# A change to a kernel

A Trainium2 kernel in raw Bass. Each change is traced through the code before it is run; then its result is given, and at the end why.

## The inputs

From the reference program:

~~~python
kernel_name = 'mk_cond_seq_d4_seqx_r4_98c09a'
~~~

The reference program's inputs, by name, type and shape:

~~~text
x: float32 [2, 1024, 256]
cond_1024: float32 [2, 256]
L0_cond_attention_weights: float32 [256, 16]
L0_cond_temperature: float32 [1, 1, 16]
L0_cond_values: float32 [256, 16, 64]
L0_cond_operator: float32 [1024, 256]
L0_cond_ff1: float32 [512, 256]
L0_cond_ff1_bias: float32 [1, 1, 256]
L0_cond_ff2: float32 [256, 256]
L0_cond_ff2_bias: float32 [1, 1, 256]
L0_cond_ln_gamma: float32 [256]
L0_cond_ln_beta: float32 [256]
L1_cond_norm1_w: float32 [256]
L1_cond_film1_w: float32 [256, 512]
L1_cond_film1_b: float32 [512]
L1_cond_q_w: float32 [256, 256]
L1_cond_q_b: float32 [256]
L1_cond_k_w: float32 [256, 256]
L1_cond_k_b: float32 [256]
L1_cond_v_w: float32 [256, 256]
L1_cond_v_b: float32 [256]
L1_cond_proj_w: float32 [256, 256]
L1_cond_proj_b: float32 [256]
L1_cond_norm2_w: float32 [256]
L1_cond_film2_w: float32 [256, 512]
L1_cond_film2_b: float32 [512]
L1_cond_mlp_w1: float32 [256, 1024]
L1_cond_mlp_b1: float32 [1024]
L1_cond_mlp_w2: float32 [1024, 256]
L1_cond_mlp_b2: float32 [256]
L2_cond_ln_g: float32 [256]
L2_cond_ln_b: float32 [256]
L2_cond_Wg: float32 [256, 256]
L2_cond_bg: float32 [256]
L2_cond_Wb: float32 [256, 256]
L2_cond_bb: float32 [256]
L2_cond_Wqkv: float32 [768, 256]
L2_cond_bqkv: float32 [768]
L2_cond_Wp: float32 [256, 256]
L2_cond_bp: float32 [256]
L2_cond_W1: float32 [1024, 256]
L2_cond_b1: float32 [1024]
L2_cond_W2: float32 [256, 1024]
L2_cond_b2: float32 [256]
L3_cond_W_ada: float32 [256, 256]
L3_cond_b_ada: float32 [256]
L3_cond_ln1_g: float32 [256]
L3_cond_ln1_b: float32 [256]
L3_cond_Wqkv: float32 [3072, 256]
L3_cond_qn_g: float32 [64]
L3_cond_qn_b: float32 [64]
L3_cond_kn_g: float32 [64]
L3_cond_kn_b: float32 [64]
L3_cond_Wout: float32 [256, 1024]
L3_cond_mlp_g: float32 [256]
L3_cond_mlp_b: float32 [256]
L3_cond_Wgate: float32 [8, 256]
L3_cond_fc1s: float32 [8, 1024, 256]
L3_cond_b1s: float32 [8, 1024]
L3_cond_fc2s: float32 [8, 256, 1024]
L3_cond_b2s: float32 [8, 256]
~~~

## The kernel

This version passes the check below. Parts that the changes do not touch are left out, as marked.

~~~python
from contextlib import ExitStack
import concourse.bass as bass
from concourse import mybir
F32 = mybir.dt.float32
BF16 = mybir.dt.bfloat16
F32R = mybir.dt.float32r
U32 = mybir.dt.uint32
I32 = mybir.dt.int32
ALU = mybir.AluOpType
ACT = mybir.ActivationFunctionType
AX = mybir.AxisListType
P = 128
B, S, D = 2, 1024, 256
T = B * S // P
TB = S // P
KF = D // P
C = 512
NC = B * S // C
TC = C // P
H = 16
# ... lines 21 to 23 left out
CT = CAP // P
class Semaphores:
    def __init__(self, nc):
        self.nc, self.held = nc, []
    def sem(self, name):
        self.held.append(self.nc.alloc_semaphore(name=name))
        return self.held[-1]
# ... lines 31 to 37 left out
    def __init__(self, nc, sems, name):
        self.nc, self.sems, self.name, self.ctx = nc, sems, name, ExitStack()
# ... lines 40 to 44 left out
    def sb(self, name, shape, dt=F32):
        return self.ctx.enter_context(self.nc.sbuf_tensor(f"{self.name}_{name}", shape, dt))
    def ps(self, name, shape=(P, C), dt=F32):
        return self.ctx.enter_context(self.nc.psum_tensor(f"{self.name}_{name}", list(shape), dt))
    def sem(self, name):
        return self.sems.sem(f"{self.name}_{name}")
# ... lines 51 to 54 left out
    def __init__(self, s, g, w, banks):
        self.g, self.w, self.banks, M = g, w, banks, self.M
        self.fw = [s.sb(f"film_w{i}", [P, KF, 2 * D]) for i in range(2)]
        self.fb = [s.sb(f"film_b{i}", [P, M]) for i in range(2)]
        self.nw = [s.sb(f"film_n{i}", [P, KF]) for i in range(2)]
        self.raw = s.sb("film_raw", [P, 2, M, B])
        self.loaded, self.summed, self.read, self.made = (s.sem(f"film_{n}") for n in ("loaded", "summed", "read", "made"))
    def sp_load(self, sp):
        w = self.w
        for kf in range(KF):
# ... lines 65 to 88 left out
                dve.tensor_scalar(g["gain"][:, i, k, :], raw[:, i, k, :], 1.0, nw[i][:, k:k + 1],
                                  ALU.add, ALU.mult).then_inc(self.made, 1)
                dve.tensor_copy(g["shift"][:, i, k, :], raw[:, i, KF + k, :]).then_inc(self.made, 1)
# ... lines 92 to 94 left out
    HD = 64
    def __init__(self, s, g, w2, w3, film, banks):
        self.g, self.w2, self.w3, self.film, self.banks = g, w2, w3, film, banks
# ... lines 98 to 107 left out
        self.steps = 0
    def sp_load(self, sp):
        g, w2, w3 = self.g, self.w2, self.w3
        for t_, src in ((self.wgT, w2["WgT"]), (self.wbT, w2["WbT"]), (self.waT, w3["WadaT"])):
            sp.dma_start(t_[:, :, :], src.rearrange("(k p) n -> p k n", p=P)).then_inc(self.loaded, 16)
        for t_, src in ((self.lg, w2["lng"]), (self.lb, w2["lnb"]), (self.bg, w2["bg"]), (self.bb, w2["bb"]),
                        (self.ba, w3["bada"]), (self.l1b, w3["l1b"]), (self.l1g, w3["l1g"])):
            sp.dma_start(t_[:, :], columns(src), allow_slow_non_contiguous=True).then_inc(self.loaded, 16)
        for t_, src in ((self.rlg, w2["lng"]), (self.rlb, w2["lnb"]), (self.rbg, w2["bg"]), (self.rbb, w2["bb"])):
# ... lines 117 to 121 left out
        for t_, src in ((g["mlpg"], w3["mlpg"]), (g["mlpb"], w3["mlpb"])):
# ... lines 123 to 152 left out
    def step(self, dve, ins):
        self.steps += 1
        ins.then_inc(self.step_, 1)
        dve.wait_ge(self.step_, self.steps)
# ... lines 157 to 167 left out
            self.step(dve, dve.tensor_scalar(g["shift3"][:, k, :], colb[:, (2 * KF + k) * B:(2 * KF + k + 1) * B],
                                             self.ba[:, k:k + 1], self.l1b[:, k:k + 1], ALU.add, ALU.add))
        dve.tensor_copy(g["gain3"][:, :, :], self.l1g[:, :].unsqueeze(2).broadcast_to([P, KF, B])).then_inc(self.read, 1)
# ... lines 171 to 190 left out
class CentredWeights:
    HD = 64
    NQ = 3 * H * 64
    def __init__(self, s, g, w):
        self.g, self.w = g, w
        self.raw = s.sb("centre_raw", [P, self.NQ])
        self.tree, self.mean = s.sb("centre_tree", [P, 2 * H, self.HD // 2]), s.sb("centre_mean", [P, 2 * H])
        self.sums = 0
        self.loaded, self.kept, self.totals, self.means, self.centred, self.rounded, self.rest = (
            s.sem(f"centre_{n}") for n in ("loaded", "kept", "totals", "means", "centred", "rounded", "rest"))
# ... lines 201 to 214 left out
        qk = self.raw[:, 0:2 * H * self.HD].rearrange("p (n d) -> p n d", d=self.HD)
        src, n = qk, self.HD // 2
# ... lines 217 to 233 left out
def layer0(nc, sems, g, x, w, w1, w2, w3, nt):
    EPS_ATT, EPS_LN = 1e-30, 1e-6
    FT = H * 64 // P
    with Stage(nc, sems, "l0") as s:
        X, xT = g["X"], g["xT"]
        aw = s.sb("aw", [P, KF, H])
        val = [s.sb(f"val_{n}", [P, KF, H * 64], F32R) for n in ("hi", "lo")]
        op = [s.sb(f"op_{n}", [P, FT, D], F32R) for n in ("hi", "lo")]
        ff1 = s.sb("ff1", [P, 2 * KF, D])
        ff1o = [s.sb(f"ff1o_{n}", [P, KF, D], F32R) for n in ("hi", "lo")]
        ff2 = s.sb("ff2", [P, KF, D])
        temp = s.sb("temp", [H, 1])
# ... lines 246 to 249 left out
        cp = [s.sb(f"csum_{n}", [P, KF, C], F32R) for n in ("hi", "lo")]
# ... lines 251 to 258 left out
        ap = [s.sb(f"aT_{n}", [P, 3, C], F32R) for n in ("hi", "lo")]
        oT = s.sb("oT", [P, KF, C])
        oTp = [s.sb(f"oT_{n}", [P, KF, C], F32R) for n in ("hi", "lo")]
# ... lines 262 to 264 left out
        st, mv, rstd = s.sb("st", [P, T, 6]), s.sb("mv", [P, T, 2]), s.sb("rstd", [P, T])
# ... lines 266 to 270 left out
        later = LaterGains(s, g, w2, w3, film, bank[6:8])
# ... lines 272 to 279 left out
        ahead, madei, xturned, xcopied, xcopied_a = (s.sem(n) for n in ("l1_weights", "ident_made", "x_turned", "x_copied", "x_copied_odd"))
        xloaded = [s.sem(f"x_loaded{c}") for c in range(NC)]
        scores = [bank[n] for n in (0, 1, 6, 7)]
        ident = g["ident"]
# ... lines 284 to 451 left out
            def score(c):
                pe.wait_ge(xcopied, c + 1)
                pe.wait_ge(xcopied_a, c + 1)
                for kf in range(KF):
                    mm = pe.matmul(scores[c][0:H, :], aw[:, kf, :], xT[:, kf, c * C:(c + 1) * C],
                                   start=kf == 0, stop=kf == KF - 1)
                mm.then_inc(atts, 1)
# ... lines 459 to 547 left out
        def _(dve):
            n_ch = [0]
            def step(ins):
                n_ch[0] += 1
                ins.then_inc(ch, 1)
                dve.wait_ge(ch, n_ch[0])
# ... lines 554 to 581 left out
            PIECES = 4
# ... lines 583 to 625 left out
            for c in range(NC):
# ... lines 627 to 661 left out
                for t in range(TC):
# ... lines 663 to 665 left out
                    to = X if c == NC - 1 else res
                    dve.tensor_tensor(to[:, tt, :], bank[4 + t // 2][:, (t % 2) * D:(t % 2 + 1) * D], res[:, tt, :],
# ... lines 668 to 678 stand in the diff
    OWN = 0
    def __init__(self, s, X, gain, shift, ident, banks, eps, mean=True, bufs=2, name="norm"):
        self.X, self.gain, self.shift, self.ident, self.banks = X, gain, shift, ident, banks
        self.eps, self.mean, self.bufs = eps, mean, bufs
        self.st, self.mv = s.sb(f"{name}_st", [P, T, 6]), s.sb(f"{name}_mv", [P, T, 2])
        self.rstd, self.sq = s.sb(f"{name}_rstd", [P, T]), s.sb(f"{name}_sq", [P, T])
        self.xn = s.sb(f"{name}_xn", [P, 2 * TC, D])
        self.out = s.sb(f"{name}_out", [P, bufs, KF, C])
        self.chain, self.inverse, self.root = s.sem(f"{name}_chain"), s.sem(f"{name}_inverse"), s.sem(f"{name}_root")
        self.normed, self.turned, self.ready = s.sem(f"{name}_normed"), s.sem(f"{name}_turned"), s.sem(f"{name}_ready")
        self.steps = 0
    def slot(self, c, t):
        return self.xn[:, (c % 2) * TC + t, :]
    def step(self, dve, ins):
        self.steps += 1
        ins.then_inc(self.chain, 1)
        dve.wait_ge(self.chain, self.steps)
    def dve_stats(self, dve, c):
        ts = slice(c * TC, (c + 1) * TC)
# ... lines 698 to 715 left out
    def act_root(self, act, c):
        act.wait_ge(self.inverse, c + 1 - self.OWN)
        ts = slice(c * TC, (c + 1) * TC)
        act.activation(self.rstd[:, ts], self.rstd[:, ts], ACT.Sqrt).then_inc(self.root, 1)
# ... lines 720 to 736 left out
        for kf in range(KF):
# ... lines 738 to 743 left out
        for kf in range(KF):
# ... lines 745 to 751 left out
    def __init__(self, sems, carry, X, eps, mean, name):
        self.X, self.eps, self.mean, self.bufs, self.steps = X, eps, mean, 2, 0
        at = self.SMALL
        self.xnA = carry[:, self.FIRST].rearrange("p (t d) -> p t d", d=D)
        self.st = carry[:, at:at + 6 * T].rearrange("p (t n) -> p t n", n=6)
        self.mv = carry[:, at + 6 * T:at + 8 * T].rearrange("p (t n) -> p t n", n=2)
        self.rstd, self.sq = carry[:, at + 8 * T:at + 9 * T], carry[:, at + 9 * T:at + 10 * T]
        self.chain, self.inverse, self.root, self.normed, self.turned, self.ready = (sems.sem(f"{name}_{n}") for n in (
            "chain", "inverse", "root", "normed", "turned", "ready"))
    def attach(self, s, gain, shift, ident, banks):
        self.gain, self.shift, self.ident, self.banks = gain, shift, ident, banks
        self.xnB = s.sb("norm_xn", [P, TC, D])
        self.out = s.sb("norm_out", [P, self.bufs, KF, C])
        return self
    def slot(self, c, t):
        return (self.xnB if c % 2 else self.xnA)[:, t, :]
# ... lines 768 to 772 left out
def layer1_qkv(nc, sems, g, w, norm):
    with Stage(nc, sems, "l1qkv") as s:
        full, vf = s.sb("qk", [P, 2 * KF, C]), s.sb("v", [P, TC, D])
        X = g["X"]
        wq, wk, wv = (g[f"l1_{n}"] for n in ("qw", "kw", "vw"))
        st, mv, rstd = s.sb("l0_st", [P, TC, 6]), s.sb("l0_mv", [P, TC, 2]), s.sb("l0_rstd", [P, TC])
# ... lines 779 to 782 left out
        nt = norm.attach(s, g["gain"][:, 0], g["shift"][:, 0], g["ident"], bank[0:2])
        chain0, inverse0, root0, gained0, done0 = (s.sem(f"l0_{n}") for n in ("chain", "inverse", "root", "gained", "done"))
        loaded, scaled, qks, qkc, vs, vc, qkh, qkl, vh, vl = (s.sem(n) for n in (
            "loaded", "bias_scaled", "qk_sum", "qk_copied", "v_sum", "v_copied", "qk_hi", "qk_lo", "v_hi", "v_lo"))
# ... lines 787 to 901 left out
        X, qp, kp, vp, ident = g["X"], g["qp"], g["kp"], g["vp"], g["ident"]
        wp, bp = s.sb("wp", [P, KF, D]), g["l1_bp"]
        prob = s.sb("prob", [P, 2, S])
        pT = [s.sb(f"pT_{n}", [P, 2, TB, C], F32R) for n in ("hi", "lo")]
        oT = g["l1_oT"]
        nmax, total, inv = (s.sb(n, [P, T]) for n in ("nmax", "total", "inv"))
        score = [s.ps(f"score{i}", (P, S)) for i in range(2)]
        ring = [s.ps(f"ring{i}") for i in range(2)]
        ob = [s.ps(f"out{i}") for i in range(KF)]
        (loaded, xbs, scores, maxes, exps, filled, his, emptied, outs, outc, inverse) = (s.sem(n) for n in (
            "loaded", "bias_added", "scores", "maxes", "exps", "ring_filled", "turned_hi", "ring_emptied", "out_sum",
            "out_copied", "inverse"))
        ahead = s.sem("mlp_weights")
# ... lines 915 to 1049 left out
def layer1_mlp(nc, sems, g, w, w2nd, norm, nxt):
    F = 4 * D // P
    with Stage(nc, sems, "l1mlp") as s:
        X = g["X"]
# ... lines 1054 to 1057 left out
        yp = [s.sb(f"y_{n}", [P, 2, F, C], F32R) for n in ("hi", "lo")]
        w1p = [s.sb(f"w1_{n}", [P, KF, 4 * D], F32R) for n in ("hi", "lo")]
        w2p = [s.sb(f"w2_{n}", [P, F, D], F32R) for n in ("hi", "lo")]
        xp = [s.sb(f"x_{n}", [P, 2, KF, C], F32R) for n in ("hi", "lo")]
        bank = [s.ps(f"bank{i}") for i in range(8)]
        nt = norm.attach(s, g["gain"][:, 1], g["shift"][:, 1], g["ident"], bank[0:2])
# ... lines 1064 to 1216 left out
    LAG = 3
    N = B * H
# ... lines 1219 to 1254 left out
        def store(n):
            sp.wait_ge(self.ocopied, n + 1)
            for c in range(2):
                sp.dma_start(self.out[n, :, c * C:(c + 1) * C],
                             self.osb[c * self.hd:(c + 1) * self.hd, n % 2, :]).then_inc(self.stored[n % 2], 16)
# ... lines 1260 to 1277 left out
        def score(g):
            n, t = divmod(g, TB)
            u = n % 2
            if t == 0:
                self.need(pe, self.loaded[u], (n // 2 + u) * 16 * self.LOADS)
            self.need(pe, self.exps, g - 1)
            for i, (x, y) in enumerate(PASSES):
                for c in range(2):
                    r = slice(c * self.hd, (c + 1) * self.hd)
                    mm = pe.matmul(self.score[t % 2][:, c * C:(c + 1) * C], self.Q[u][r, x, t * P:(t + 1) * P],
                                   self.K[u][r, y, :], start=i == 0, stop=i == 2)
            mm.then_inc(self.scores, 1)
# ... lines 1290 to 1373 left out
def load_pair(sp, tiles, parts, m, hd, loaded):
    (K, Q), (q, k) = tiles, parts
    for h in range(2):
        n, r = 2 * m + h, 64 * h
        sp.dma_start(Q[r:r + 2 * hd, :].bitcast(F32), q[n, :, :, :].rearrange("p d s -> (p d) s")).then_inc(loaded, 16)
        sp.dma_start(K[r + hd:r + 3 * hd, :].bitcast(F32), k[n, :, :, :].rearrange("p d s -> (p d) s")).then_inc(loaded, 16)
        sp.dma_start(Q[r + 2 * hd:r + 3 * hd, :].bitcast(F32), q[n, 0, :, :]).then_inc(loaded, 16)
        sp.dma_start(K[r:r + hd, :].bitcast(F32), k[n, 0, :, :]).then_inc(loaded, 16)
class NarrowPairs:
    LAG = 2
    N = B * H // 2
    SLOTS = 4
    EARLY = 2
    LOADS = 8
# ... lines 1388 to 1394 stand in the diff
        self.Q = self.Q + [s.sb("Q3", [P, S], F32R)]
        self.vs = s.sb("vs", [P, self.SLOTS, 2, TB, self.mw])
# ... lines 1397 to 1405 left out
        self.stored = [s.sem(f"stored{i}") for i in range(2)]
        (self.constants, self.staged, self.rowsums, self.maxes, self.high, self.split, self.turned, self.shifted,
         self.scores, self.exps, self.mixed, self.ocopied) = (s.sem(n) for n in (
# ... lines 1409 to 1414 stand in the diff
    def there(self, m):
# ... lines 1416 to 1421 stand in the diff
        def load(m):
            u = m % self.SLOTS
            self.need(sp, self.scores, 4 * TB * (m - self.SLOTS + 1))
            load_pair(sp, (self.K[u], self.Q[u]), (self.q, self.k), m, hd, self.loaded[u])
        def store(m):
            o = m % 2
            sp.wait_ge(self.ocopied, m + 1)
            for h in range(2):
                for c in range(2):
                    r = self.mw * (2 * h + c)
                    sp.dma_start(self.out[2 * m + h, :, c * C:(c + 1) * C], self.osb[r:r + hd, o, :]).then_inc(self.stored[o], 16)
            sp.dma_start(self.sums[2 * m:2 * m + 2, :].rearrange("a (c w) -> (a c) w", w=C),
                         self.osb[hd:P:self.mw, o, :]).then_inc(self.stored[o], 16)
        def place_shift(m):
            u = m % self.SLOTS
            sp.wait_ge(self.turned, m + 1)
            for h in range(2):
                for q in range(4):
# ... lines 1440 to 1445 stand in the diff
        for m in self.TURNS:
            if m == 3:
                self.side.sp_load(sp, 1)
                self.side.sp_load_rest(sp)
# ... lines 1450 to 1467 left out
        for u in range(2):
            sp.wait_ge(self.stored[u], 16 * self.STORES * self.N // 2)
    def pe_program(self, pe):
        def row(m, t, h, c):
            u, r = m % self.SLOTS, 64 * h
# ... lines 1473 to 1478 stand in the diff
            if c == 1:
                mm.then_inc(self.rowsums, 1)
        def ahead_of_scores(t, h, c):
# ... lines 1482 to 1491 stand in the diff
                      self.Q[u][r:r + self.SPLIT + 2, c * C:(c + 1) * C], start=True, stop=True).then_inc(self.scores, 1)
        def mix(m, k, part):
            g = TB * m + k
            if part == 0:
# ... lines 1496 to 1507 left out
        for m in self.TURNS:
            for k in range(TB):
                mr, tr = self.ahead(m, k)
                for phase in range(2):
                    for c in range(2):
# ... lines 1513 to 1530 stand in the diff
                mr, tr = self.ahead(m, k)
                if m == self.N - 3 and k == 2:
                    self.first.dve_inverse(dve, 0)
                if not self.there(mr):
# ... lines 1535 to 1540 left out
                if tr == TB - 1:
# ... lines 1542 to 1544 left out
                    parts = self.parts_nm[:, :].rearrange("p (h a t) -> p h a t", h=2, a=2)
# ... lines 1546 to 1551 left out
        temp = self.side.raw[:, 0:TC * D].rearrange("p (t d) -> p t d", d=D)
        temps = [lambda t: self.tokens.nt.slot(0, t), lambda t: temp[:, t, :]]
        for c in range(NC // B):
            self.first.dve_divide(dve, c)
        dve.wait_ge(self.first.xbs, T)
        for c in range(NC // B):
# ... lines 1558 to 1564 stand in the diff
    def act_program(self, act):
        def ocopy(m):
# ... lines 1567 to 1584 stand in the diff
    def pool_program(self, pool):
        for u in range(self.SLOTS):
            pool.memset(self.vs[:, u, :, :, :], 1.0 / self.vscale).then_inc(self.constants, 1)
        for m in range(self.N):
# ... lines 1589 to 1594 left out
            for h in range(2):
                ins = pool.tensor_copy(self.vs[:, m % self.SLOTS, h, :, 0:self.hd], self.V[:, 2 * m + h, :, :])
# ... lines 1597 to 1599 left out
def layer2_qkv(nc, sems, g, w, norm):
    HD = D // H
    with Stage(nc, sems, "l2qkv") as s:
        X, V, wT = g["X"], g["V2"], g["w2qkvT"]
        wv_ = wT[:, :].rearrange("p (k m c) -> p k c m", k=KF, c=3)
        bc, br = g["bc2"], g["br2"]
        full = s.sb("full", [P, 2, 4, C])
        hi, lo = s.sb("hi", [P, 2, 4, C], F32R), s.sb("lo", [P, 2, 4, C], F32R)
        ones, early = s.sem("k_ones"), s.sem("first_pairs")
        bank = [s.ps(f"bank{i}") for i in range(8)]
# ... lines 1610 to 1634 stand in the diff
            for u in range(NarrowPairs.SLOTS):
                for h in range(2):
                    pool.memset(g["l2K"][u][64 * h + 32:64 * h + 64, :].bitcast(F32), 1.0).then_inc(ones, 1)
                    pool.wait_ge(ones, 2 * u + h + 1)
        @block.scalar
        def _(act):
            nt.act_scale(act, 0)
            def qk(c):
# ... lines 1643 to 1682 left out
        def _(dve):
# ... lines 1684 to 1686 left out
            def split(c):
# ... lines 1688 to 1696 left out
                for t in range(TC):
                    dve.wait_ge(vs, c * 2 + t // 2 + 1)
                    dve.tensor_tensor(V[:, b * H:(b + 1) * H, (c * TC + t) % TB, :],
                                      bank[6 + t // 2][:, (t % 2) * D:(t % 2 + 1) * D].rearrange("p (h d) -> p h d", h=H),
                                      bv, ALU.add).then_inc(vc, 1)
            for c in range(NC):
# ... lines 1703 to 1711 stand in the diff
        def _(sp):
            heads.sp_program(sp)
# ... lines 1714 to 1725 left out
class HeadsToTokens:
    J = H * 64 // P
    PIECES, LOADS = J * D // C, 4
    def __init__(self, sems, g, out):
        self.out, self.raw, self.wT = out, g["o3T"], g["w3oT"]
        self.parts = [g["w3o_hi"], g["w3o_lo"]]
        self.loaded = [sems.sem(f"l3o_loaded{c}") for c in range(NC)]
        self.high, self.split = sems.sem("l3o_weights_hi"), sems.sem("l3o_weights_lo")
# ... lines 1734 to 1743 left out
def project_out(nc, sems, g, name, o):
    J, W = o.J, 32
# ... lines 1746 to 1849 left out
class ResultsL2:
    HD, J = D // H, KF
# ... lines 1852 to 1871 left out
    def pool_bias(self, pool):
        X = self.g["X"]
# ... lines 1874 to 1882 left out
    def dve_inverse(self, dve, b):
        sm = self.g["l2_sums"][:, b, :]
        dve.wait_ge(self.sl[b], 16)
        dve.reciprocal(sm, sm).then_inc(self.inverted[b], 1)
# ... lines 1887 to 1889 left out
    def sp_inverses(self, sp, b):
        sp.wait_ge(self.kept[b], 16)
        for c in range(b * NC // B, (b + 1) * NC // B):
# ... lines 1893 to 1895 left out
            for j in range(self.J):
                src = self.g["inverses"][b * H + j * n:b * H + (j + 1) * n, at:at + C]
                sp.dma_start(self.inv[:, c % (NC // B), j, :],
                             src.unsqueeze(1).broadcast_to([n, self.HD, C])).then_inc(self.inv_loaded[c], 16)
    def dve_divide(self, dve, c):
        dve.wait_ge(self.loaded[c], 16 * self.J)
        dve.wait_ge(self.inv_loaded[c], 16 * self.J)
        for j in range(self.J):
            o = self.piece(c, j)
            dve.tensor_tensor(o, o, self.inv[:, c % (NC // B), j, :], ALU.mult).then_inc(self.divided, 1)
# ... lines 1906 to 1912 stand in the diff
        self.rstd, self.var, self.tmp = (small[:, at + i * T:at + (i + 1) * T] for i in (8, 9, 10))
        self.outs, self.added, self.chain, self.inverse, self.root, self.scaled, self.shifted, self.done = (
            sems.sem(f"l2_{n}") for n in ("product", "added", "chain", "inverse", "root", "scaled", "shifted", "done"))
    def pe_out(self, pe, c, bank, t0, t1):
        J, wo = self.o.J, self.g["w2pT"]
        pe.wait_ge(self.o.divided, (c + 1) * J)
        for t in range(t0, t1):
            for jj in range(J):
                mm = pe.matmul(bank[:, t * D:(t + 1) * D], self.o.piece(c, jj)[:, t * P:(t + 1) * P],
                               wo[:, jj * D:(jj + 1) * D], start=jj == 0, stop=jj == J - 1)
            if t % 2 == 1:
                mm.then_inc(self.outs, 1)
    def step(self, dve, ins):
        self.steps += 1
        ins.then_inc(self.chain, 1)
        dve.wait_ge(self.chain, self.steps)
    def dve_residual(self, dve, c, bank):
        for t in range(TC):
            tt = c * TC + t
            dve.wait_ge(self.outs, tt // 2 + 1)
# ... lines 1933 to 1938 stand in the diff
        for i, t in enumerate(range(c * TC, (c + 1) * TC)):
            dve.wait_ge(self.chain, self.steps + i + 1)
# ... lines 1941 to 1956 stand in the diff
            dve.scalar_tensor_tensor(temp(t), self.X[:, tt, :], self.mv[:, tt, 0:1],
                                     self.g["rgain2"][:, tt // TB, :], ALU.subtract, ALU.mult).then_inc(self.scaled, 1)
    def pool_shift(self, pool, c):
        for t in range(c * TC, (c + 1) * TC):
# ... lines 1961 to 1985 stand in the diff
        b = c * C // S
        if c >= self.bufs:
            act.wait_ge(self.split, (c - self.bufs + 1) * KF)
# ... lines 1989 to 1993 left out
    def dve_split(self, dve, c):
        for kf in range(KF):
            dve.wait_ge(self.written, c * KF + kf + 1)
            dve.wait_ge(self.ready, c * KF + kf + 1)
            dve.tensor_tensor(self.parts[1][:, c % self.bufs, kf, :], self.out[:, c % self.bufs, kf, :],
                              self.parts[0][:, c % self.bufs, kf, :].bitcast(F32), ALU.subtract).then_inc(self.split, 1)
    def wait_split(self, eng, c):
# ... lines 2001 to 2019 stand in the diff
            "qk_sum", "qk_copied", "squared", "v_sum", "v_copied", "chain", "inverse", "root", "normed", "turned",
# ... lines 2021 to 2026 stand in the diff
            o.sp_results(sp, 1)
# ... lines 2028 to 2045 left out
        def _(pe):
            def turn(tt, i):
# ... lines 2048 to 2051 left out
                for j in range(8):
                    for h in range(2):
                        r = slice(h * P // 2, (h + 1) * P // 2)
                        mm = pe.transpose(tb[:, h * C + j * P // 2:h * C + (j + 1) * P // 2],
                                          xn[r, i * W + j * P:i * W + (j + 1) * P], ident[r, r])
                        if j == 7:
                            mm.then_inc(turned, 1)
# ... lines 2059 to 2065 stand in the diff
                    if tt >= 1 and half == 0:
                        if i < 2:
                            pe.wait_ge(squared, (tt - 1) * 2 + i + 1)
# ... lines 2069 to 2074 stand in the diff
                                           start=kf == 0 and p_ == 0, stop=kf == KF - 1 and p_ == 2)
                    if half:
# ... lines 2077 to 2094 left out
        def _(act):
# ... lines 2096 to 2101 left out
            for tt in range(T):
# ... lines 2103 to 2122 left out
                act.wait_ge(inverse, tt + 1)
                if tt == 0:
                    act.wait_ge(epsd, 1)
# ... lines 2126 to 2135 stand in the diff
        @block.vector
        def _(dve):
            n = [0]
            def step(ins):
                n[0] += 1
                ins.then_inc(ch, 1)
                dve.wait_ge(ch, n[0])
            def scaled(tt, i):
                dve.wait_ge(turned, 2 * (2 * tt + i + 1))
                if tt >= 1:
                    dve.wait_ge(los, 2 * (tt - 1) + i + 1)
# ... lines 2147 to 2157 stand in the diff
                    nt.dve_split(dve, LATER[tt])
                dve.wait_ge(squared, (tt + 1) * 2)
                dve.tensor_reduce(ss[:, u, :], sq[:, :].rearrange("p (n d) -> p n d", d=HD), AX.X, ALU.add).then_inc(inverse, 1)
                if tt >= 1:
                    scaled(tt - 1, 1)
                dve.wait_ge(root, tt + 1)
                step(dve.reciprocal(rstd[:, u, :], rstd[:, u, :]))
# ... lines 2165 to 2196 stand in the diff
                    pool.wait_ge(his, 2 * tt + i + 1)
                    pool.tensor_tensor(lo[:, i, :], full[:, i, :], hi[:, i, :].bitcast(F32), ALU.subtract).then_inc(los, 1)
class ExpertWeights:
    F = 4 * D // P
    QW = 4
    def __init__(self, nc, sems, sb, w):
        self.w = w
        F = self.F
        self.n1, self.n2 = sb("moe_n1", [P, 2, KF * 4 * D]), sb("moe_n2", [P, 2, F * D])
        self.w1T = [sb(f"moe_w1T_{n}", [P, 2, KF * 4 * D], F32R) for n in ("hi", "lo")]
        self.w2T = [sb(f"moe_w2T_{n}", [P, 2, F * D], F32R) for n in ("hi", "lo")]
        self.loaded = [[sems.sem(f"moe_w{m + 1}_loaded{i}") for i in range(2)] for m in range(2)]
        self.high = [sems.sem(f"moe_w{m + 1}_hi") for m in range(2)]
        self.split = [sems.sem(f"moe_w{m + 1}_lo") for m in range(2)]
# ... lines 2211 to 2230 left out
def layer3_experts(nc, sems, g, w, out, ew):
    VALS = 6
# ... lines 2233 to 2494 left out
            def step(ins):
                n[0] += 1
                ins.then_inc(ch, 1)
                dve.wait_ge(ch, n[0])
# ... lines 2499 to 2634 left out
def build(nc, d, out):
# ... lines 2636 to 2641 left out
    with ExitStack() as always:
        def sb(ctx, name, shape, dt=F32):
            g[name] = ctx.enter_context(nc.sbuf_tensor(name, shape, dt))
# ... lines 2645 to 2663 left out
        with ExitStack() as layer2:
# ... lines 2665 to 2689 left out
            with ExitStack() as weights3:
# ... lines 2691 to 2693 left out
                with Semaphores(nc) as sems:
                    with ExitStack() as qkv3:
                        sb(qkv3, "w3hi", [P, KF * 3 * H * 64], F32R)
                        sb(qkv3, "w3lo", [P, KF * 3 * H * 64], F32R)
                        with ExitStack() as c:
                            sb(c, "V2", [P, B * H, TB, D // H])
                            sb(c, "n4", [P, TC * D + 22 * T])
                            with ExitStack() as pairs:
# ... lines 2702 to 2704 left out
                                g["l2Q"] = [g["l2Q0"], g["l2Q1"], g["k3first"][:, :, :].rearrange("p a c -> p (a c)")]
                                layer2_qkv(nc, sems, g, w[2], norm3)
                                first = ResultsL2(sems, g, o2, w[2])
# ... lines 2708 to 2714 stand in the diff
                        sb(weights3, name, shape, dt)
                    o = HeadsToTokens(sems, g, o3)
                    heads_stage(nc, sems, g, "l3h", Heads, g["q3k3"], g["v3"], o3, 64, 1.0, lambda s: o,
# ... lines 2718 to 2739 left out
~~~

## The check

Each version is built for the chip and then run in the instruction-level simulator with its race detector on. The run must end, and the outputs must be finite and agree with the reference within bounds. A version can fail by a data race, a semaphore race, a deadlock, NaN or inf, wrong values, a read of memory that it has not written, or a refusal by the build. The simulator fills memory that was never written with NaN and refuses most reads of bytes that still belong to an earlier tile. The race detector takes semaphore waits and drains, with what follows from them, as order. Queue order serves between TensorE's matmuls and transposes, except in the row-tile case below; on another engine it does not order a compute instruction's write after an earlier compute instruction's read, whatever the distance. It also counts as data races, when nothing orders them, two engines on one PSUM bank and 32-partition quadrant, reads included; two matmuls from different row tiles of one tiling mode into one bank and quadrant; and two Pool instructions in which different Q7 cores both read or both write the same 16 partitions, the cores being counted from each operand's start partition. A wait on an engine's compute instruction covers its earlier compute instructions. Most reads of SBUF or PSUM bytes last written under another tensor's name are refused, padding included.

## Change 1, to the kernel above

~~~diff
--- before.py
+++ after.py
@@ -668,11 +668,11 @@
                                       ALU.add).then_inc(f2d, 1)
 def dve_inverse_root(dve, y, v, tmp, step, last):
     step(dve.tensor_scalar(y.bitcast(I32), v.bitcast(I32), -0.5, 1597463007.0, ALU.mult, ALU.add))
-    for i in range(4):
+    for i in range(3):
         step(dve.tensor_tensor(tmp, y, y, ALU.mult))
         step(dve.scalar_tensor_tensor(tmp, tmp, -0.5, v, ALU.mult, ALU.mult))
         ins = dve.scalar_tensor_tensor(y, tmp, 1.5, y, ALU.add, ALU.mult)
-        if i < 3:
+        if i < 2:
             step(ins)
     ins.then_inc(last, 1)
 class NormTurn:
@@ -1388,7 +1388,7 @@
     STORES = 5
     SPLIT = 48
     OUT = 5
-    def __init__(self, s, parts, V, out, ident, hd, vscale, tiles, pending):
+    def __init__(self, s, parts, V, out, ident, hd, vscale, tiles, pending, later):
         self.V, (self.out, self.sums), self.hd, self.vscale = V, out, hd, vscale
         self.mw = 32
         (self.K, self.Q), self.pending = tiles, pending
@@ -1409,6 +1409,7 @@
              "v_constants", "v_staged", "row_scores", "maxima", "maxima_hi", "maxima_lo", "maxima_turned",
              "shift_in_stack", "scores", "exps", "mixed", "out_copied"))
         self.q, self.k = parts
+        self.last_store, self.second_pair = later
     def need(self, eng, sem, value):
         if value > 0:
             eng.wait_ge(sem, value)
@@ -1416,6 +1417,8 @@
         return 0 <= m < self.N
     def ahead(self, m, k):
         return (m + 1, k + 4) if k < 4 else (m + 2, k - 4)
+    def part(self, mr, phase, i):
+        return (1 - phase, i, 2 * phase + i) if mr < self.N else (1 - i, phase, 2 * phase + i)
     TURNS = range(-2, B * H // 2 + 1)
     def sp_program(self, sp):
         hd = self.hd
@@ -1440,6 +1443,7 @@
                     r, row = 32 * q + h * 2 * TB, 64 * h + self.SPLIT
                     sp.dma_start(self.Q[u][row:row + 2, :].bitcast(F32).rearrange("a (t q w) -> a t q w", t=TB, q=4)[:, :, q, :],
                                  self.shift[r:r + 2 * TB, :]).then_inc(self.shifted, 16)
+        self.last_store(sp)
         for sem, value in self.pending:
             sp.wait_ge(sem, value)
         self.side.sp_load(sp, 0)
@@ -1473,6 +1477,8 @@
             if c == 0:
                 if t == 0:
                     self.need(pe, self.loaded[u], (m // self.SLOTS + (u >= self.EARLY)) * 16 * self.LOADS)
+                    if m == 1:
+                        pe.wait_ge(self.second_pair, 2 * 16 * self.LOADS)
                 self.need(pe, self.maxes, (TB * m + t) * 2 + h - 1)
             mm = pe.matmul(self.rowb[h][:, c * C:(c + 1) * C], self.Q[u][r:r + self.SPLIT, t * P:(t + 1) * P],
                            self.K[u][r:r + self.SPLIT, c * C:(c + 1) * C], start=True, stop=True)
@@ -1482,10 +1488,10 @@
             r = 64 * h
             pe.matmul(self.score[2 - 2 * h][:, :], self.Q[0][r:r + self.SPLIT, t * P:(t + 1) * P],
                       self.K[0][r:r + self.SPLIT, c * C:(c + 1) * C], start=True, stop=True)
-        def score(m, k, h, c):
+        def score(m, k, h, c, place):
             u, r = m % self.SLOTS, 64 * h
-            v = 4 * (TB * m + k) + 2 * (1 - h) + c
-            if k == 0 and h == 1 and c == 0:
+            v = 4 * (TB * m + k) + place
+            if k == 0 and place == 0:
                 pe.wait_ge(self.shifted, 8 * 16 * (m + 1))
             self.need(pe, self.exps, v - 2)
             pe.matmul(self.score[v % 3][:, :], self.K[u][r:r + self.SPLIT + 2, k * P:(k + 1) * P],
@@ -1513,18 +1519,19 @@
                         if self.there(mr):
                             row(mr, tr, phase, c)
                         if self.there(m):
-                            score(m, k, 1 - phase, c)
+                            score(m, k, *self.part(mr, phase, c))
                         elif m < 0 and self.there(mr):
                             ahead_of_scores(tr, 1 - phase, c)
                     mine, kk = (m, k - self.LAG) if k >= self.LAG else (m - 1, k - self.LAG + TB)
                     if self.there(mine) and (phase == 0 or 0 < kk < TB - 1):
                         mix(mine, kk, phase)
-                early = TB * (m - self.N + 2) + k - self.OUT
-                if 0 <= early < 4 * NC // B and early % 2 == 0:
-                    c, half = divmod(early // 2, 2)
-                    if half == 0:
-                        pe.wait_ge(self.maxes, 2 * TB * self.N)
-                    self.tokens.pe_out(pe, c, self.rowb[c], 2 * half, 2 * half + 2)
+                step = TB * (m - self.N + 2) + k - self.OUT
+                if step == 0:
+                    pe.wait_ge(self.maxes, 2 * TB * self.N)
+                if 0 <= step < 2:
+                    self.tokens.pe_out(pe, 0, self.rowb[0], 2 * step, 2 * step + 2)
+                elif 2 <= step < 6:
+                    self.tokens.pe_out(pe, 1, self.rowb[1], step - 2, step - 1)
     def dve_program(self, dve):
         for m in self.TURNS:
             for k in range(TB):
@@ -1558,7 +1565,7 @@
             self.tokens.dve_residual(dve, c, self.rowb[c])
             self.tokens.dve_stats(dve, c)
             self.tokens.dve_centre(dve, c, temps[c])
-            self.tokens.dve_finish(dve, c, temps[c])
+            self.tokens.dve_finish(dve, c, range(TC), temps[c])
             self.tokens.dve_normed_in(dve, c)
             if c == 0:
                 self.tokens.nt.dve_norm(dve, 0)
@@ -1567,18 +1574,22 @@
             act.wait_ge(self.mixed, TB * (m + 1))
             self.need(act, self.stored[m % 2], 16 * self.STORES * (m // 2))
             act.activation(self.osb[:, m % 2, :], self.ob[:, :], ACT.Copy).then_inc(self.ocopied, 1)
+        for sem, value in self.pending:
+            act.wait_ge(sem, value)
         for m in self.TURNS:
             for k in range(TB):
                 g = TB * m + k
-                for h in (1, 0):
-                    if h == 0 and k == self.LAG - 1 and self.there(m - 1):
+                mr, tr = self.ahead(m, k)
+                for phase in range(2):
+                    if phase == 1 and k == self.LAG - 1 and self.there(m - 1):
                         ocopy(m - 1)
                     if not self.there(m):
                         continue
-                    for c in range(2):
-                        v = 4 * g + 2 * (1 - h) + c
+                    for i in range(2):
+                        h, c, place = self.part(mr, phase, i)
+                        v = 4 * g + place
                         act.wait_ge(self.scores, v + 1)
-                        if h == 1 and c == 0:
+                        if place == 0:
                             self.need(act, self.mixed, g - 3)
                         act.activation(self.pT[:, g % 4, h, c * C:(c + 1) * C], self.score[v % 3][:, :],
                                        ACT.Exp).then_inc(self.exps, 1)
@@ -1610,25 +1621,30 @@
         nt = norm.attach(s, g["gain2"], g["shift2"], g["ident"], bank[0:2])
         sums, fulls, his, los, stored, vs, vc = (s.sem(n) for n in (
             "qk_sum", "qk_full", "qk_hi", "qk_lo", "stored", "v_sum", "v_copied"))
+        def store(sp, c):
+            b, at = c * C // S, c * C % S
+            for n in range(4):
+                qk, m = divmod(n, KF)
+                for part, (src, made) in enumerate(((hi, his), (lo, los))):
+                    sp.wait_ge(made, c * 4 + n + 1)
+                    h0 = b * H + m * (P // HD)
+                    sp.dma_start(g["q2k2"][qk][h0:h0 + P // HD, part, :, at:at + C],
+                                 src[:, c % 2, n, :].bitcast(F32)).then_inc(stored, 16)
+        g["l2_last_store"] = lambda sp: store(sp, NC - 1)
+        g["l2_second_pair"] = early
         block = s.block()
         @block.sync
         def _(sp):
             for c in range(NC):
-                b, at = c * C // S, c * C % S
                 if c >= 2:
                     m = c - 2
                     sp.wait_ge(ones, 2 * (m + 1))
                     load_pair(sp, (g["l2K"][m], g["l2Q"][m]), g["q2k2"], m, HD, early)
-                for n in range(4):
-                    qk, m = divmod(n, KF)
-                    for part, (src, made) in enumerate(((hi, his), (lo, los))):
-                        sp.wait_ge(made, c * 4 + n + 1)
-                        h0 = b * H + m * (P // HD)
-                        sp.dma_start(g["q2k2"][qk][h0:h0 + P // HD, part, :, at:at + C],
-                                     src[:, c % 2, n, :].bitcast(F32)).then_inc(stored, 16)
-                if c + 1 < NC:
+                if c < NC - 1:
+                    store(sp, c)
+                if c < NC // B:
                     sp.wait_ge(stored, (c + 1) * 8 * 16)
-            sp.wait_ge(early, 2 * 8 * 16)
+            sp.wait_ge(early, 8 * 16)
         g["l2_pending"] = [(stored, NC * 8 * 16)]
         @block.gpsimd
         def _(pool):
@@ -1703,9 +1719,9 @@
                 if c + 2 < NC:
                     nt.dve_norm(dve, c + 2)
                 split(c)
-def heads_stage(nc, sems, g, name, form, parts, V, out, hd, vscale, side, tiles, pending, first=None, tokens=None):
+def heads_stage(nc, sems, g, name, form, parts, V, out, hd, vscale, side, tiles, pending, first=None, tokens=None, later=()):
     with Stage(nc, sems, name) as s:
-        heads = form(s, parts, V, out, g["ident"], hd, vscale, tiles, pending)
+        heads = form(s, parts, V, out, g["ident"], hd, vscale, tiles, pending, *later)
         heads.side, heads.first, heads.tokens = side(s), first, tokens
         block = s.block()
         @block.sync
@@ -1906,7 +1922,8 @@
 class TokensL2:
     EPS, AT = 1e-5, TC * D + 11 * T
     def __init__(self, sems, g, o, nt):
-        self.g, self.o, self.nt, self.X, self.steps = g, o, nt, g["X"], 0
+        self.g, self.o, self.nt, self.X, self.steps, self.product_count, self.done_count = g, o, nt, g["X"], 0, 0, 0
+        self.products, self.done_pool = sems.sem("l2_products"), sems.sem("l2_done_by_pool")
         small, at = g["n4"], self.AT
         self.st = small[:, at:at + 6 * T].rearrange("p (t n) -> p t n", n=6)
         self.mv = small[:, at + 6 * T:at + 8 * T].rearrange("p (t n) -> p t n", n=2)
@@ -1933,6 +1950,9 @@
             dve.tensor_tensor(self.X[:, tt, :], bank[:, t * D:(t + 1) * D], self.X[:, tt, :], ALU.add).then_inc(self.added, 1)
     def dve_stats(self, dve, c):
         cs = slice(c * TC, (c + 1) * TC)
+        if c >= self.nt.OWN:
+            self.steps = dve_moments(dve, self.st, self.mv, self.X, c, self.chain, self.steps, self.inverse, self.added)
+            return
         for t in range(c * TC, (c + 1) * TC):
             dve.wait_ge(self.added, t + 1)
             dve.bn_stats(self.st[:, t, :], self.X[:, t, :]).then_inc(self.chain, 1)
@@ -1941,16 +1961,16 @@
             dve.bn_aggr(self.mv[:, t, :], self.st[:, t, :]).then_inc(self.chain, 1)
         self.steps += 2 * TC
         dve.wait_ge(self.chain, self.steps)
-        to = self.var if c < self.nt.OWN else self.rstd
-        self.step(dve, dve.tensor_scalar(to[:, cs], self.mv[:, cs, 1], self.EPS, None, ALU.add))
-        if c < self.nt.OWN:
-            dve_inverse_root(dve, self.rstd[:, cs], self.var[:, cs], self.tmp[:, cs], lambda ins: self.step(dve, ins), self.root)
-        else:
-            dve.reciprocal(self.rstd[:, cs], self.rstd[:, cs]).then_inc(self.inverse, 1)
+        self.step(dve, dve.tensor_scalar(self.var[:, cs], self.mv[:, cs, 1], self.EPS, None, ALU.add))
+        dve_inverse_root(dve, self.rstd[:, cs], self.var[:, cs], self.tmp[:, cs], lambda ins: self.step(dve, ins), self.root)
     def act_root(self, act, c):
         cs = slice(c * TC, (c + 1) * TC)
         act.wait_ge(self.inverse, c + 1 - self.nt.OWN)
-        act.activation(self.rstd[:, cs], self.rstd[:, cs], ACT.Sqrt).then_inc(self.root, 1)
+        act.activation(self.rstd[:, cs], self.mv[:, cs, 1], ACT.Sqrt, bias=self.nt.eps_tile[:, 0:1]).then_inc(self.root, 1)
+    def dve_inverse(self, dve, c):
+        cs = slice(c * TC, (c + 1) * TC)
+        dve.wait_ge(self.root, c + 1)
+        self.step(dve, dve.reciprocal(self.rstd[:, cs], self.rstd[:, cs]))
     def dve_centre(self, dve, c, temp):
         for t in range(TC):
             tt = c * TC + t
@@ -1961,25 +1981,66 @@
             pool.wait_ge(self.scaled, t + 1)
             pool.tensor_tensor(self.X[:, t, :], self.X[:, t, :], self.g["rshift2"][:, t // TB, :],
                                ALU.add).then_inc(self.shifted, 1)
-    def dve_finish(self, dve, c, temp):
+    def pool_finish(self, pool, c, ts, temp):
+        made = self.product_count
+        for t in ts:
+            pool.wait_ge(self.scaled, c * TC + t + 1)
+            pool.tensor_scalar(temp(t), temp(t), self.rstd[:, c * TC + t:c * TC + t + 1], 1.0,
+                               ALU.mult, ALU.mult).then_inc(self.products, 1)
+        self.product_count += len(ts)
+        for i, t in enumerate(ts):
+            tt = c * TC + t
+            pool.wait_ge(self.products, made + i + 1)
+            pool.wait_ge(self.shifted, tt + 1)
+            pool.tensor_tensor(self.X[:, tt, :], temp(t), self.X[:, tt, :], ALU.add).then_inc(self.done_pool, 1)
+    def dve_finish(self, dve, c, ts, temp):
         dve.wait_ge(self.root, c + 1)
-        for t in range(TC):
+        for t in ts:
             tt = c * TC + t
             dve.wait_ge(self.scaled, tt + 1)
             dve.wait_ge(self.shifted, tt + 1)
             dve.scalar_tensor_tensor(self.X[:, tt, :], temp(t), self.rstd[:, tt:tt + 1], self.X[:, tt, :],
                                      ALU.mult, ALU.add).then_inc(self.done, 1)
+            self.done_count += 1
     def dve_normed_in(self, dve, c):
-        dve.wait_ge(self.done, (c + 1) * TC)
+        dve.wait_ge(self.done, self.done_count)
+        if (c + 1) * TC > self.done_count:
+            dve.wait_ge(self.done_pool, (c + 1) * TC - self.done_count)
         self.nt.dve_stats(dve, c)
+def dve_moments(dve, st, mv, X, c, chain, steps, made, added=None):
+    ts = range(c * TC, (c + 1) * TC)
+    for t in ts:
+        if added is not None:
+            dve.wait_ge(added, t + 1)
+        dve.bn_stats(st[:, t, :], X[:, t, :]).then_inc(chain, 1)
+    for i, t in enumerate(ts):
+        dve.wait_ge(chain, steps + i + 1)
+        dve.bn_aggr(mv[:, t, :], st[:, t, :]).then_inc(made if i == TC - 1 else chain, 1)
+    return steps + 2 * TC - 1
 class NormTurnParts(CarriedNorm):
     SMALL, OWN = TC * D, 2
     def __init__(self, sems, carry, X, eps, mean, name):
         super().__init__(sems, carry, X, eps, mean, name)
         self.tmp = carry[:, self.SMALL + 10 * T:self.SMALL + 11 * T]
         self.written, self.split = sems.sem(f"{name}_written"), sems.sem(f"{name}_split")
-    def attach(self, s, gain, shift, ident, banks):
+    def dve_stats(self, dve, c):
+        if c < self.OWN:
+            super().dve_stats(dve, c)
+        else:
+            self.steps = dve_moments(dve, self.st, self.mv, self.X, c, self.chain, self.steps, self.inverse)
+    def act_root(self, act, c):
+        act.wait_ge(self.inverse, c + 1 - self.OWN)
+        ts = slice(c * TC, (c + 1) * TC)
+        act.activation(self.rstd[:, ts], self.mv[:, ts, 1], ACT.Sqrt, bias=self.eps_tile[:, 0:1]).then_inc(self.root, 1)
+    def dve_norm(self, dve, c):
+        if c >= self.OWN:
+            ts = slice(c * TC, (c + 1) * TC)
+            dve.wait_ge(self.root, c + 1)
+            self.step(dve, dve.reciprocal(self.rstd[:, ts], self.rstd[:, ts]))
+        super().dve_norm(dve, c)
+    def attach(self, s, gain, shift, ident, banks, eps_tile):
         super().attach(s, gain, shift, ident, banks)
+        self.eps_tile = eps_tile
         self.parts = [s.sb(f"norm_{n}", [P, self.bufs, KF, C], F32R) for n in ("hi", "lo")]
         return self
     def act_scale(self, act, c):
@@ -2001,19 +2062,19 @@
         eng.wait_ge(self.split, (c + 1) * KF)
 def layer3_qkv(nc, sems, g, w, o, l2, norm):
     HD, W = 64, H * 64
-    OUT, LATER = {1: 2, 5: 3}, {2: 1, 6: 2, 10: 3}
+    OUT, LATER = {1: 2, 5: 3}, {2: 1, 7: 2, 11: 3}
     with Stage(nc, sems, "l3qkv") as s:
         X, wp, ident = g["X"], (g["w3hi"], g["w3lo"]), g["ident"]
         tb = s.ps("turns", (P, W))
         sumb = [s.ps(f"{n}_sum", (P, W)) for n in ("q", "k", "v")]
-        nt = norm.attach(s, g["gain3"], g["shift3"], ident, [tb[:, kf * C:(kf + 1) * C] for kf in range(KF)])
+        heps = s.sb("head_eps", [P, 1])
+        nt = norm.attach(s, g["gain3"], g["shift3"], ident, [tb[:, kf * C:(kf + 1) * C] for kf in range(KF)], heps)
         qk = s.sb("qk", [P, 2, 2 * W])
         hi, lo = s.sb("hi", [P, 2, W], F32R), s.sb("lo", [P, 2, W], F32R)
         spare = g["V2"][:, :, :, :].rearrange("p n t d -> p (n t d)")
         vsb, sq = [s.sb("v", [P, W])[:, :], spare[:, 2 * W:3 * W]], spare[:, 0:2 * W]
         xn = s.sb("xn", [P, 2 * W])
         ss, rstd = s.sb("ss", [P, 2, 2 * H]), s.sb("rstd", [P, 2, 2 * H])
-        heps = s.sb("head_eps", [P, 1])
         full = s.sb("full", [P, 2, W])
         early = s.sem("first_head")
         (sums, copied, squared, vs, vc, ch, inverse, root, normed, turned, fulls, his, los) = (s.sem(n) for n in (
@@ -2021,6 +2082,8 @@
             "full", "hi", "lo"))
         epsd = s.sem("head_eps")
         stored, vstored = [s.sem(f"stored{i}") for i in range(2)], [s.sem(f"v_stored{i}") for i in range(2)]
+        def temp(c):
+            return lambda t: nt.slot(c, t)
         block = s.block()
         @block.sync
         def _(sp):
@@ -2059,7 +2122,7 @@
             nt.pe_turn(pe, 0)
             for tt in range(T):
                 c, t = divmod(tt, TC)
-                if t == 0:
+                if t == 0 and c > 0:
                     nt.wait_split(pe, c)
                 for j in range(6):
                     i, half = divmod(j, 2)
@@ -2069,6 +2132,8 @@
                         else:
                             pe.wait_ge(vc, tt)
                     for kf in range(KF):
+                        if tt == 0 and j == 0:
+                            pe.wait_ge(nt.split, kf + 1)
                         for p_, (x, y) in enumerate(PASSES):
                             mm = pe.matmul(sumb[i][:, half * C:(half + 1) * C], nt.parts[x][:, c % 2, kf, t * P:(t + 1) * P],
                                            wp[y][:, (kf * 6 + j) * C:(kf * 6 + j + 1) * C],
@@ -2126,10 +2191,10 @@
                 act.activation(rstd[:, tt % 2, :], ss[:, tt % 2, :], ACT.Sqrt, bias=heps[:, 0:1], scale=1.0 / HD).then_inc(root, 1)
                 if tt >= 1:
                     round_hi(tt - 1, 1)
-                if tt in OUT:
-                    l2.act_root(act, OUT[tt])
-                if tt - 3 in OUT:
-                    nt.act_root(act, OUT[tt - 3])
+                if tt - 1 in OUT:
+                    l2.act_root(act, OUT[tt - 1])
+                if tt - 4 in OUT:
+                    nt.act_root(act, OUT[tt - 4])
             for i in range(2):
                 round_hi(T - 1, i)
         g["l3_pending"] = [(stored[i], T * 32) for i in range(2)] + [(vstored[i], T // 2 * 16) for i in range(2)]
@@ -2147,11 +2212,11 @@
                 dve.tensor_scalar(full[:, i, :].rearrange("p (j h q) -> p j h q", j=8, h=2),
                                   tb[:, :].rearrange("p (h j q) -> p j h q", h=2, j=8), g["headln"][:, 2 * i:2 * i + 1],
                                   g["headln"][:, 2 * i + 1:2 * i + 2], ALU.mult, ALU.add).then_inc(fulls, 1)
-            def temp(c):
-                return lambda t: nt.slot(c, t)
             nt.dve_norm(dve, 1)
             o.dve_inverse(dve, 1)
             nt.dve_split(dve, 0)
+            for c in range(NC // B, NC):
+                o.dve_divide(dve, c)
             for tt in range(T):
                 u = tt % 2
                 if tt in LATER:
@@ -2165,32 +2230,30 @@
                 dve.tensor_tensor(xn[:, :].rearrange("p (n d) -> p n d", d=HD),
                                   qk[:, u, :].rearrange("p (n d) -> p n d", d=HD),
                                   rstd[:, u, :].unsqueeze(2).broadcast_to([P, 2 * H, HD]), ALU.mult).then_inc(normed, 1)
-                if tt == 0:
-                    o.dve_divide(dve, 2)
                 if tt + 1 in OUT:
                     l2.dve_residual(dve, OUT[tt + 1], sumb[2])
                 scaled(tt, 0)
-                if tt == 3:
-                    o.dve_divide(dve, 3)
                 for a, c in OUT.items():
-                    if tt == a - 1:
+                    if tt == a:
                         l2.dve_stats(dve, c)
-                    if tt == a:
+                    if tt == a + 1:
                         dve.wait_ge(nt.turned, (c - 1) * KF)
+                        l2.dve_inverse(dve, c)
                         l2.dve_centre(dve, c, temp(c))
-                    if tt == a + 1:
-                        l2.dve_finish(dve, c, temp(c))
                     if tt == a + 2:
+                        l2.dve_finish(dve, c, range(0, TC // 2), temp(c))
+                    if tt == a + 3:
                         l2.dve_normed_in(dve, c)
-                    if tt == a + 3:
+                    if tt == a + 4:
                         nt.dve_norm(dve, c)
             scaled(T - 1, 1)
         @block.gpsimd
         def _(pool):
             pool.memset(heps[:, :], 1e-5).then_inc(epsd, 1)
             for tt in range(T):
-                if tt - 1 in OUT:
-                    l2.pool_shift(pool, OUT[tt - 1])
+                if tt - 2 in OUT:
+                    l2.pool_shift(pool, OUT[tt - 2])
+                    l2.pool_finish(pool, OUT[tt - 2], range(TC // 2, TC), temp(OUT[tt - 2]))
                 for i in range(2):
                     if tt >= 1:
                         pool.wait_ge(stored[i], tt * 32)
@@ -2708,7 +2771,8 @@
                                 norm4 = NormTurnParts(sems, g["n4"], g["X"], 1e-5, True, "l3qkv_norm")
                                 tokens = TokensL2(sems, g, first, norm4)
                                 heads_stage(nc, sems, g, "l2h", NarrowPairs, g["q2k2"], g["V2"], o2, D // H, D ** -0.5,
-                                            lambda s: CentredWeights(s, g, w[3]), (g["l2K"], g["l2Q"]), g["l2_pending"], first, tokens)
+                                            lambda s: CentredWeights(s, g, w[3]), (g["l2K"], g["l2Q"]), g["l2_pending"], first, tokens,
+                                            ((g["l2_last_store"], g["l2_second_pair"]),))
                             layer3_qkv(nc, sems, g, w[3], first, tokens, norm4)
                     for name, shape, dt in (("o3T", [P, 2, H * 64 // P, C], F32), ("w3o_hi", [P, H * 64 // P * D], F32R),
                                             ("w3o_lo", [P, H * 64 // P * D], F32R)):
~~~

### Trace

1. Hunks in order.
- `dve_inverse_root`: 3 Newton rounds in place of 4.
- `NarrowPairs`: takes `later`. `part` gives a new (h, c, place) order. `last_store(sp)` runs before the pending waits, PE waits `second_pair` for m == 1, and `score` gets `place`.
- `pe_out` is respread over `rowb[0]` and `rowb[1]`. ACT gets pending waits and the new exp order.
- `layer2_qkv`: `store(sp, c)` becomes a function and chunk 3 moves to the next stage. `stored` is waited only for c < 2, and the closing `early` wait drops from 256 to 128.
- `heads_stage`: forwards `later`.
- `TokensL2`/`NormTurnParts`: `dve_moments`, Sqrt with a bias tile, then a DVE reciprocal; `pool_finish` with `products` and `done_pool`.
- `layer3_qkv`: `heps` is allocated earlier, `LATER` changes, divides move to the front, the split wait is per kf, and the schedule shifts.
- `build`: passes the pair.

2. Newton rounds. The bit-trick start is off by about 3.4%. The rounds give roughly 1.7e-3, 5e-6, and then below fp32 rounding. The `i < 2` test leaves the third `ins` for `last`. Accuracy holds.

3. Score order. For m = 15 every `mr` is 16 or 17, so (phase, i) gives (h, c) = (1,0), (0,0), (1,1), (0,1) at places 0 to 3. PE and ACT both call `part`, so they agree on v. Do different row tiles meet in one `score[v % 3]` bank? Score v follows `self.need(pe, self.exps, v - 2)`, so exp v-3 has read that bank and matmul v-3 is over. The `pT` reuse wait `mixed, g - 3` sits at place 0, ahead of all four writes. The waits inside `mix` are left out; for a lag of two steps, `exps` has already reached 4g+7 through the score waits.

4. `pe_out`. Step 0 is m = 14, k = 5. The last rows are issued at m = 14, k = 3 (mr = 15, tr = 7), so `maxes` 256 can be reached. Steps 0 and 1 fill `rowb[0]`, two t each. Steps 2 to 5 fill `rowb[1]` one t each, and `outs` still rises at t = 1 and t = 3. DVE reads a bank only after its `outs` count, when PE has moved to another bank. Waiting `divided` for c = 1 at k = 7 needs DVE's consecutive divides; no printed line makes those wait for later PE work.

5. `layer2_qkv` SP, by hand.
- c = 0: `store(0)`, then wait `stored` 128.
- c = 1: `store(1)`, then wait 256.
- c = 2: `load_pair` m = 0 issues 8 DMAs on `early`, then `store(2)`. The `stored` wait is skipped because 2 < NC // B is false.
- c = 3: `load_pair` m = 1 issues 8 more DMAs on the same `early`; no store and no `stored` wait.
- Last: `sp.wait_ge(early, 8 * 16)`.

The loads of pair 0 read chunks 0 and 1 of `q2k2`, whose stores are covered by the 256 wait.

6. Does anything make pair 0 finish before pair 1 is issued? Between the two `load_pair` calls stand the `his`/`los` waits of `store(2)` and `sp.wait_ge(ones, 2 * (m + 1))`. Those concern DVE and Pool, not the load DMAs. Nothing printed waits on `early` there.

At the final wait, 16 DMAs can therefore be in flight, promising 256 increments in total. A value of 128 can be made of some increments of pair 0 and some of pair 1. The Trainium skill's DMA page says each participating engine posts its own +1, that completion is not FIFO per issuing engine, and that two DMAs in flight sharing a semaphore let a wait pass before the earlier one has landed. Issue order on SP does not rescue it. The old wait for 256 needed every increment and was unambiguous.

7. Does a later line repair pair 0? In the next stage `row` uses `(m // self.SLOTS + (u >= self.EARLY)) * 16 * self.LOADS`. For m = 0 that is 0, and `need` skips it. The new `if m == 1: pe.wait_ge(self.second_pair, 2 * 16 * self.LOADS)` comes only with m = 1, after the rows of m = 0 have read `Q[0]` and `K[0]`. Pair 0 thus rests on the ambiguous 128, so a data race on those tiles follows from the same cause. The wait itself is the semaphore race and is met earlier.

8. `last_store` reads `hi`/`lo` after their stage closes. ACT waits pending, and SP's later loads also stand behind it. The old code already left chunk 3's DMA in flight, but now slot 0 (chunk 2) is in flight too. If both stages start at one base, `full` covers the first 16 KiB, where `Q3` and `vs` (4 + 8 KiB) fit. The allocations after those are left out, so this stays open and not charged.

9. `dve_moments`. It makes 4 stats and 3 aggregate increments on `chain`, matching `steps + 2 * TC - 1`. The last aggregate raises `inverse`, which covers the earlier ones. ACT waits counts 1 and 2 for c = 2 and 3. `heps` is memset by Pool, and ACT waits `epsd` at tt = 0, before its first `act_root` at tt = 2.

10. `pool_finish`. It waits `scaled`, raised after `dve_inverse`'s chained reciprocal, so `rstd` is ready. `products` orders its in-place write, and `shifted` orders X. `done_count` is 8, then 10, then 12, so `done_pool` waits are 2 and 4, equal to what Pool posts. All operands are SBUF.

11. Layer 3 schedule. For c = 2, residual is at tt 0, stats 1, centre 2, finish 3, stats 4 and norm 5; ACT roots come at tt 2 and 5. Apart from the residual's `outs`, which PE raises at its tt 1, each of these waits is met by work of the same or an earlier tt. Split 2 at tt 7 precedes use at 8; split 3 at 11 precedes 12. At tt = 0 PE waits `nt.split, kf + 1` before each kf, which replaces the full wait. No cycle appears.

12. Ranking. The closing `early` wait of 128 with two pairs outstanding is ambiguous whatever the timing, and it comes before the unordered reads of pair 0 it leads to. The open place in step 8 is only possible. A semaphore race is forecast, with a data race on `Q[0]`/`K[0]` as the alternative label.

Verdict before the run: it fails with a semaphore race (chance of passing: 8 in 100).

### Result

The version failed with a semaphore race.

~~~text
SemaphoreRace: SP (I-5081) waits for semaphore $119 l2qkv_first_pairs >= 128, which can be met by SP (I-4712) (incremented it to 16), SP (I-4713) (incremented it to 32), SP (I-4714) (incremented it to 48), SP (I-4715) (incremented it to 64), SP (I-4716) (incremented it to 80), SP (I-4717) (incremented it to 96), SP (I-4718) (incremented it to 112), SP (I-4719) (incremented it to 128) and also by SP (I-4737) (incremented it to 144), SP (I-4738) (incremented it to 160), SP (I-4739) (incremented it to 176), SP (I-4740) (incremented it to 192), SP (I-4741) (incremented it to 208), SP (I-4742) (incremented it to 224), SP (I-4743) (incremented it to 240), SP (I-4744) (incremented it to 256): on hardware the wait may pass after either.
~~~

## Trying a fix

Steps 5 and 6 found it. `I-5081` is the closing wait for 128; `I-4712` to `I-4719` are pair 0's loads, `I-4737` to `I-4745`'s range through `I-4744` pair 1's. Each pair needs its own semaphore, keeping the shortened wait; PE's count then becomes one pair's.

~~~diff
--- before.py
+++ after.py
@@ -1479,5 +1479,5 @@
                     self.need(pe, self.loaded[u], (m // self.SLOTS + (u >= self.EARLY)) * 16 * self.LOADS)
                     if m == 1:
-                        pe.wait_ge(self.second_pair, 2 * 16 * self.LOADS)
+                        pe.wait_ge(self.second_pair, 16 * self.LOADS)
                 self.need(pe, self.maxes, (TB * m + t) * 2 + h - 1)
             mm = pe.matmul(self.rowb[h][:, c * C:(c + 1) * C], self.Q[u][r:r + self.SPLIT, t * P:(t + 1) * P],
@@ -1617,5 +1617,5 @@
         full = s.sb("full", [P, 2, 4, C])
         hi, lo = s.sb("hi", [P, 2, 4, C], F32R), s.sb("lo", [P, 2, 4, C], F32R)
-        ones, early = s.sem("k_ones"), s.sem("first_pairs")
+        ones, early, second_pair = s.sem("k_ones"), s.sem("first_pairs"), s.sem("second_pair")
         bank = [s.ps(f"bank{i}") for i in range(8)]
         nt = norm.attach(s, g["gain2"], g["shift2"], g["ident"], bank[0:2])
@@ -1632,5 +1632,5 @@
                                  src[:, c % 2, n, :].bitcast(F32)).then_inc(stored, 16)
         g["l2_last_store"] = lambda sp: store(sp, NC - 1)
-        g["l2_second_pair"] = early
+        g["l2_second_pair"] = second_pair
         block = s.block()
         @block.sync
@@ -1640,5 +1640,5 @@
                     m = c - 2
                     sp.wait_ge(ones, 2 * (m + 1))
-                    load_pair(sp, (g["l2K"][m], g["l2Q"][m]), g["q2k2"], m, HD, early)
+                    load_pair(sp, (g["l2K"][m], g["l2Q"][m]), g["q2k2"], m, HD, (early, second_pair)[m])
                 if c < NC - 1:
                     store(sp, c)
~~~

Only pair 0's eight DMAs now raise `early`, so 128 needs all of them, and 128 on `second_pair` covers pair 1 before PE's rows of m = 1. The change takes one more semaphore. The larger risk is step 8: `hi` and `lo` are still read by the last stores after their stage closes, and left-out allocations of the next stage may overlie them. A pass is likelier than not. Chance of passing: 77 in 100.

The patched version passed the check.

The run confirms the separate counts and the shortened wait; the patched version was not run on a chip. The patch cures the fault and gives up none of the change. The try's "`I-4745`'s range" is false: the message lists pair 1 as `I-4737` to `I-4744`. The checker raised no fault over step 8's stores, and no hunk was tested alone.

## Why change 1 failed

The deciding rule stands in the Trainium skill's DMA page: a DMA's completion is counted by engines that finish independently, so with two DMAs in flight on one semaphore a wait for part of their total can pass before the earlier one has landed. Before the change, the closing wait asked for the full total.

A chip could be harmed: matmuls for m = 0 could read `Q[0]` and `K[0]` before they land. That page reports such stale reads on trn2; this kernel was not run there.

The trace in hindsight. The forecast was right, and steps 5 and 6 decided it. Step 7 correctly carried the fault on to `Q[0]` and `K[0]`; the data race named there has the same cause and is removed by the same repair. One side claim in step 3 is false: the count 4g+7 does not hold for the last two steps, g = 126 and 127, which are mixed at m = 16, where no scores are issued and the score waits have stopped at 509. The fault did not turn on it. Step 8 rested on left-out allocations; the patched version keeps that last store in flight and its run raised no fault, which settles the doubt for the checker only. Step 3 left the waits inside `mix` unseen, and step 4 could not see every DVE wait; the patched version keeps those lines as well.

To carry over. When a change lowers a wait on a DMA semaphore from the total to a part of it, check whether later DMAs on that semaphore can already be in flight at the wait, with nothing ordering their increments after those that the wait counts. If so, give each group its own semaphore, wait for the first group before the next is issued, or keep the wait for the total.
